# A change to a kernel

A Trainium2 kernel in Tile. Each change is traced through the code before it is run; then its result is given, and at the end why.

## The inputs

From the reference program:

~~~python
kernel_name = 'mk_vit_tower_d1_tok_img256_4c2545'
~~~

The reference program's inputs, by name, type and shape:

~~~text
x: float32 [16, 3, 512, 512]
L0_tok_W: float32 [256, 768]
L0_tok_b: float32 [256]
L0_attn_w_qkv: float32 [256, 768]
L0_attn_w_out: float32 [256, 256]
L0_attn_b_out: float32 [256]
L0_attn_kan_a: float32 [256]
L0_attn_kan_b: float32 [256]
L0_ffn_sW1: float32 [256, 256]
L0_ffn_sb1: float32 [256]
L0_ffn_sW2: float32 [256, 128]
L0_ffn_sb2: float32 [128]
L0_ffn_sW3: float32 [128, 256]
L0_ffn_sb3: float32 [256]
L0_ffn_eW1: float32 [4, 256, 128]
L0_ffn_eb1: float32 [4, 128]
L0_ffn_eW2: float32 [4, 128, 64]
L0_ffn_eb2: float32 [4, 64]
L0_ffn_eW3: float32 [4, 64, 256]
L0_ffn_eb3: float32 [4, 256]
L0_ffn_gW: float32 [256, 4]
L0_ffn_gb: float32 [4]
~~~

## The kernel

This version passes the check below. Parts that the changes do not touch are left out, as marked.

~~~python
from contextlib import ExitStack
import numpy as np
import concourse.bass as bass
import concourse.tile as tile
from concourse import mybir
from concourse._compat import with_exitstack
from concourse.bass import ds, ts
from concourse.masks import make_identity
FP = mybir.dt.float32
AF = mybir.ActivationFunctionType
ALU = mybir.AluOpType
AX = mybir.AxisListType
PSUM = bass.MemoryType.PSUM
DRAM = bass.MemoryType.DRAM
P = 128
E = 256
NPAIR = 4
HD = 32
N = 1024
NT = N // P
PD = 768
NKC = PD // P
NE = 4
EPS = 1e-5
SCALE = HD**-0.5
# ... lines 26 to 28 left out
INV_2PI = float(np.float32(1.0 / (2.0 * np.pi)))
# ... lines 30 to 33 left out
FPR = mybir.dt.float32r
# ... lines 35 to 40 left out
GS = 4
NW5 = 4 * (NE + 1)
PE, ACT, DVE, POOL, SP = "pe", "act", "dve", "pool", "sp"
GO = PE, None
LAG, LOAD, TABLE, PER_COLUMN, SWITCH, IDLE = 0.2, 4.5, 1.28, 1.0 / 600, 0.15, 0.3
PACES = ((0.42, 3), (0.70, 1.5), (0, 0))
@with_exitstack
def plain_path(ctx: ExitStack, tc: tile.TileContext, a: dict, out: bass.AP, verdict: bass.AP):
    nc = tc.nc
    xT = a["xT"]
    B = xT.shape[0]
    NG = N // P * 4
# ... lines 53 to 55 left out
    const = pool("const", 1)
# ... lines 57 to 70 left out
    smp = pool("smp", 1)
    big = pool("big", 2, PSUM)
# ... lines 73 to 75 left out
    def load(shape, src, name):
        t = const.tile(shape, FP, tag=name, name=name)
        nc.sync.dma_start(out=t, in_=src)
        return t
    def row_everywhere(src, n, name):
        return load([P, n], src.unsqueeze(0).to_broadcast([P, n]), name)
    def halves(src):
        return src.rearrange("(c p) e -> p c e", p=P)
    wt = load([P, NKC, E], halves(a["tok_wT"]), "wt")
    tokb = row_everywhere(a["tok_b"], E, "tokb")
    w_qkv = a["w_qkv"]
    wq = load([P, 2, E], halves(a["wq"]), "wq")
    wk = load([P, 2, E], halves(w_qkv[:, E : 2 * E]), "wk")
    wv = load([P, 2, E], halves(w_qkv[:, 2 * E :]), "wv")
    wo = load([P, 2, E], halves(a["w_out"]), "wo")
    bout = row_everywhere(a["b_out"], E, "bout")
    w1s = load([P, 2, 256], halves(a["sW1"]), "w1s")
    b1s = load([P, 2], a["sb1"].rearrange("(c p) -> p c", p=P), "b1s")
    w2s = load([P, 2, P], halves(a["sW2"]), "w2s")
    b2s = load([P, 1], a["sb2"].unsqueeze(1), "b2s")
    w3s = load([P, E], a["sW3"], "w3s")
    w1e = load([P, 2 * NE, P], a["eW1"].rearrange("e (c p) f -> p (e c) f", p=P), "w1e")
    b1e = load([P, NE], a["eb1"].rearrange("e p -> p e"), "b1e")
    w2e = load([P, NE, 64], a["eW2"].rearrange("e p f -> p e f"), "w2e")
    b2e = load([P, 2], a["eb2"].rearrange("(u s) p -> (s p) u", s=2), "b2e")
    w3e = load([P, 2, E], a["eW3"].rearrange("(u s) p f -> (s p) u f", s=2), "w3e")
    b3 = const.tile([NW5, E], FPR, tag="b3", name="b3")
    biases = ff2.tile([NW5, 2, E], FP, tag="e1", name="biases")
    half = load([NW5, 2], a["half"], "half")
    for i in range(4):
        nc.sync.dma_start(out=biases[ds((NE + 1) * i, NE), 0, :], in_=a["eb3"])
        nc.sync.dma_start(
            out=biases[ds((NE + 1) * i + NE, 1), 0, :], in_=a["sb3"].unsqueeze(0)
        )
    nc.vector.tensor_copy(b3, biases[:, 0, :])
    nc.vector.tensor_sub(biases[:, 1, :], biases[:, 0, :], b3.bitcast(FP))
    nc.vector.tensor_scalar(biases[:, 1, :], biases[:, 1, :], half[:, 1:2], None, ALU.mult)
    nc.vector.scalar_tensor_tensor(
        b3, b3.bitcast(FP), half[:, 0:1], biases[:, 1, :], ALU.mult, ALU.add
    )
    sel = const.tile([NW5, 2, P], FPR, tag="sel", name="sel")
# ... lines 117 to 124 stand in the diff
    nc.gpsimd.memset(quarter, 2**30)
    pack = load([P, PACK0 + 32], a["pack"], "pack")
    ident = const.tile([P, P], FP, tag="ident", name="ident")
    make_identity(nc, ident)
    coef = const.tile([P, 2, 2, 8], FP, tag="coef", name="coef")
    mixes = ff2.tile([P, 512], FP, tag="e2", name="mixes")
    kp, km, sign = (
        mixes[:, ts(i, 32)].rearrange("p (e f j) -> p e f j", e=2, f=2) for i in range(3)
    )
    nc.sync.dma_start(out=mixes[:, 0:32], in_=a["mix_p"])
    nc.sync.dma_start(out=mixes[:, 32:64], in_=a["mix_m"])
    nc.sync.dma_start(out=mixes[:, 64:96], in_=a["sign"].unsqueeze(0).to_broadcast([P, 32]))
    cos, sin = ([t[:, :, i, :] for t in (coef, kp, km)] for i in range(2))
    nc.vector.tensor_add(*cos)
    nc.vector.tensor_sub(*sin)
    nc.vector.tensor_mul(coef, coef, sign)
    mhalf = const.tile([P, 4], FP, tag="mhalf", name="mhalf")
    nc.gpsimd.memset(mhalf, -0.5)
    spare = const.tile([P, 2], FP, tag="spare", name="spare")
    nc.gpsimd.memset(spare, 0.0)
    health = const.tile([P, 2 * NPAIR * B], FP, tag="health", name="health")
    nc.gpsimd.memset(health, 0.0)
    v = const.tile([P, NT, NPAIR, 96], FP, tag="v", name="v")
    nc.gpsimd.memset(v[:, :, :, 32:64], 1.0)
    k4 = const.tile([P, 2, N], FPR, tag="k4", name="k4")
    aT = const.tile([P, 2, N], FP, tag="aT", name="aT")
    hnT = const.tile([P, 2, N], FP, tag="hnT", name="hnT")
    hT = const.tile([P, 2, 512], FP, tag="hT", name="hT")
    w5 = const.tile([NW5, 512], FPR, tag="w5", name="w5")
    bands = const.tile([P, 4, 4, NE + 1], FPR, tag="bands", name="bands")
    nc.gpsimd.memset(bands.bitcast(FP), 0.0)
    nc.gpsimd.memset(bands.bitcast(FP)[:, :, 0:2, NE : NE + 1], 1.0)
    clock = {e: 0.0 for e in (PE, ACT, DVE, POOL, SP)}
# ... lines 158 to 163 left out
    now = {"chain": 0, "bank": 0, "stream": 0, "table": None}
    locks = set()
    def put(engine, queue, cost, deps, key, action):
        queues[engine].setdefault(queue, []).append((cost, deps, key, action))
    def begin(engine, deps):
        if any(d not in done for d in deps):
            return None
        return max([clock[engine]] + [done[d] + LAG for d in deps])
    def side_tile(name):
        taken = chains[1 - now["chain"]]["bank"]
        i = now["bank"] = 1 - (now["bank"] if taken is None else taken)
        chains[now["chain"]]["bank"] = i
        return side.tile([P, 512], FP, tag=f"side{i}", name=name)
    def matmul(out, lhsT, rhs, start, stop):
        now["stream"] += max(rhs.shape[-1], P)
        nc.tensor.matmul(out=out, lhsT=lhsT, rhs=rhs, start=start, stop=stop)
    def transpose(out, in_):
        now["stream"] += P
        nc.tensor.transpose(out, in_, ident)
    def hold(key):
        yield lambda: key not in locks
        locks.add(key)
    def mark(*key):
        done[key] = chains[now["chain"]]["ready"]
    def step(c):
        ch = chains[c]
        now["chain"] = c
        ch["bank"] = None
        need = ch["need"]
        before = now["stream"]
        on = need[0] if isinstance(need, tuple) and need[0] in clock else None
# ... lines 195 to 199 left out
        while True:
            if ch["gen"] is None:
# ... lines 202 to 204 left out
                ch["gen"] = ch["gens"].pop(0)
# ... lines 206 to 210 left out
        if on == PE:
            took = PER_COLUMN * (now["stream"] - before) + SWITCH
            ch["due"] -= took
            ch["ready"] = clock[PE] = at + took
    def settle():
        for c, ch in enumerate(chains):
# ... lines 217 to 227 left out
    def wanting(engine):
        for c, ch in enumerate(chains):
# ... lines 230 to 232 left out
            if len(need) > 2 and now["table"] != need[2]:
                continue
            yield max(clock[engine], ch["ready"] + LAG), c
    def lay(engine, queue):
        cost, deps, key, action = queues[engine][queue].pop(0)
        at = begin(engine, deps)
        clock[engine] = at + cost
        done[key] = clock[engine]
        if engine == PE:
            for ch, (pace, most) in zip(chains, PACES):
                ch["due"] = min(ch["due"] + pace * cost, most)
        action()
    def heads(engine):
        for rank, (name, steps) in enumerate(queues[engine].items()):
            at = begin(engine, steps[0][1]) if steps else None
            if at is not None:
                yield at, rank, name
    def others(limit):
        soonest = None
        again = True
        while again:
            again = False
            soonest = None
            for engine in (SP, POOL, ACT, DVE):
# ... lines 257 to 272 left out
    def run():
        while True:
            soonest = others(clock[PE])
            fixed = min(heads(PE), default=None)
# ... lines 277 to 286 left out
            elif fixed and (soonest is None or fixed[0] <= max(soonest, clock[PE])):
                lay(PE, fixed[2])
# ... lines 289 to 296 left out
    def load_x(b, j):
        b, j = b + j // (N // XT), j % (N // XT)
        if b < B:
# ... lines 300 to 304 left out
            done["x", b, j] = max(clock[PE], clock[SP]) + LOAD
    def transposed_layernorm(h, dst):
        yield from hold("s1")
        st = smp.tile([P, 4, 6], FP, tag="st", name="st")
        mv = smp.tile([P, 4, 2], FP, tag="mv", name="mv")
        for t in range(4):
            yield DVE, 0.6
            nc.vector.bn_stats(out=st[:, t, :], in_=h[:, t, :])
            nc.vector.bn_aggr(out=mv[:, t, :], in_=st[:, t, :])
        yield POOL, 1.8
        rstd = smp.tile([P, 4], FP, tag="rstd", name="rstd")
        nc.gpsimd.tensor_scalar(rstd, mv[:, :, 1], EPS, None, ALU.add)
        nc.gpsimd.tensor_tensor(rstd, rstd, mhalf, ALU.pow)
        less = smp.tile([P, 4], FP, tag="less", name="less")
        nc.gpsimd.tensor_scalar(less, mv[:, :, 0], -1.0, None, ALU.mult)
        nc.gpsimd.tensor_tensor(less, less, rstd, ALU.mult)
        hn = ffp.tile([P, 4, E], FP, tag="s1", name="hn")
        for t in range(4):
            yield ACT, 0.59
            one = slice(t, t + 1)
            nc.scalar.activation(
                hn[:, t, :], h[:, t, :], AF.Identity, bias=less[:, one], scale=rstd[:, one]
            )
        for c in range(2):
            yield GO
            ps = side_tile("lnT")
# ... lines 331 to 335 left out
    def tokens(b, half):
# ... lines 337 to 340 left out
        for t in range(4):
            j = 4 * half + t
            yield "x", b, j
            yield GO
            ps = side_tile("tok")[:, 0:E]
# ... lines 346 to 355 left out
            yield DVE, 0.41
            nc.vector.tensor_add(h[:, t, :], ps, tokb)
        mark("tokens", b, half)
    def first_norm(b, half):
# ... lines 360 to 363 left out
        yield POOL, 2.4
        nc.gpsimd.tensor_tensor(
            h, h, bout.unsqueeze(1).to_broadcast([P, 4, E]), ALU.add
        )
    def keys(b, blk):
# ... lines 369 to 373 left out
        if "ud" not in st:
            st["ud"] = udp.tile([E, 2, 2, N], INT, tag="ud", name="ud")
        for rows in range(2):
            yield GO
            ps = side_tile("k")
            for c in range(2):
                matmul(
                    out=ps,
                    lhsT=wk[:, c, ts(rows, P)],
# ... lines 383 to 386 left out
            held = chains[now["chain"]]["bank"]
            yield DVE, 1.4
            chains[now["chain"]]["bank"] = held
            n = kup.tile([P, 512], INT, tag="n", name="turns")
            nc.vector.tensor_scalar(n, ps, INV_2PI, None, ALU.mult)
            nc.vector.scalar_tensor_tensor(ps, n, -TWO_PI_A, ps, ALU.mult, ALU.add)
            yield DVE, 1.4
            chains[now["chain"]]["bank"] = held
            for part in (TWO_PI_B, TWO_PI_C):
                nc.vector.scalar_tensor_tensor(ps, n, -part, ps, ALU.mult, ALU.add)
            yield DVE, 1.4
# ... lines 398 to 400 left out
            nc.vector.tensor_scalar(u, ps, INV_2PI_REST * 2.0**31, None, ALU.mult)
            nc.vector.scalar_tensor_tensor(ui, ps, INV_2PI * 2.0**31, u, ALU.mult, ALU.add)
            yield POOL, 1.05
            nc.gpsimd.tensor_tensor(uh, ui, quarter.to_broadcast([P, 512]), ALU.add)
            for i, x in enumerate((uh, ui)):
                nc.sync.dma_start(
                    out=st["ud"][ts(rows, P), i, :, ts(blk, 512)],
                    in_=x.unsqueeze(1).to_broadcast([P, 2, 512]),
                )
            done["rows", b, rows, blk] = chains[now["chain"]]["ready"] + LOAD
    def split(src, name):
        hi, lo = (
            rup.tile([P, 512], FPR, tag=tag, name=name + half)
            for tag, half in (("r", "hi"), ("u", "lo"))
        )
        nc.vector.tensor_copy(hi, src)
        nc.vector.tensor_sub(lo, src, hi.bitcast(FP))
        return hi.bitcast(FP), lo.bitcast(FP)
    def queries(b, rows):
# ... lines 420 to 422 left out
        if b >= 2:
            yield "q", 2 * NPAIR * (b - 1) - 1
        if rows == 0:
            st["qd"] = qdp.tile([2, E, N], FP, tag="qd", name="qd")
        for blk in range(2):
            yield GO
            ps = side_tile("q")
            for c in range(2):
                matmul(
                    out=ps,
                    lhsT=wq[:, c, ts(rows, P)],
                    rhs=hnT[:, c, ts(blk, 512)],
                    start=(c == 0),
                    stop=(c == 1),
                )
            yield DVE, 1.4
            for i, x in enumerate(split(ps, "q")):
                nc.sync.dma_start(out=st["qd"][i, ts(rows, P), ts(blk, 512)], in_=x)
# ... lines 441 to 447 stand in the diff
            yield GO
            ps = side_tile("v").rearrange("p (t e) -> p t e", t=2)
            for t in range(2):
                for c in range(2):
                    matmul(
                        out=ps[:, t, :],
                        lhsT=hnT[:, c, ts(t0 + t, P)],
                        rhs=wv[:, c, :],
                        start=(c == 0),
                        stop=(c == 1),
                    )
            yield ACT, 0.93
            src = ps.rearrange("p t (i s d) -> p t i s d", s=2, d=HD)
            for s in range(2):
                nc.scalar.copy(
                    v[:, ds(t0, 2), 0 : NPAIR - 1, ds(64 * s, HD)],
                    src[:, :, 0 : NPAIR - 1, s, :],
                )
            nc.scalar.copy(last[:, ds(t0, 2), :, :], src[:, :, NPAIR - 1, :, :])
# ... lines 467 to 473 stand in the diff
                v[:, :, NPAIR - 1, ds(64 * s, HD)], images[b]["last"][:, :, s, :]
            )
        mark("all values", b)
    def gate_weights(ps):
        shape = [P, 4, NE]
# ... lines 479 to 533 stand in the diff
        yield "norm", 2 * NPAIR * (b + 1) - 1
        st = images[b]
        for half in range(2):
            h = st["h", half]
            for pr in range(2):
                yield GO
                ps = side_tile("proj").rearrange("p (t e) -> p t e", e=E)
                for t in range(2):
                    for c in range(2):
                        matmul(
                            out=ps[:, t, :],
                            lhsT=aT[:, c, ts(4 * half + 2 * pr + t, P)],
                            rhs=wo[:, c, :],
                            start=(c == 0),
                            stop=(c == 1),
                        )
                yield DVE, 0.69
                hh = h[:, ds(2 * pr, 2), :]
                nc.vector.tensor_add(hh, ps, hh)
            mark("projected", b, half)
    def gates(b, half, hT):
        yield "projected", b, half
# ... lines 556 to 572 stand in the diff
        feed(2, rest(first, weights, chains[now["chain"]]["ready"]))
    def rest(first, gen, at):
        chains[2]["ready"] = max(chains[2]["ready"], at)
        yield first
        yield from gen
    def networks(b, half, hT):
        yield from hold("networks")
        def hidden(lhsT, name):
            ps = side_tile(name)
            for c in range(2):
                matmul(
                    out=ps,
                    lhsT=lhsT(c),
                    rhs=hT[:, c, :],
# ... lines 587 to 590 left out
        def first_of_expert(e):
            yield GO
# ... lines 593 to 595 left out
            nc.scalar.activation(e1, ps, AF.Relu, bias=b1e[:, e : e + 1])
            return e1
        def second_of_experts(u, e1):
            yield GO
            ps = side_tile("e2p")
# ... lines 601 to 609 left out
            t = ff2.tile([P, 512], FP, tag="e2", name="e2")
            nc.scalar.activation(t, ps, AF.Relu, bias=b2e[:, u : u + 1])
            return t
        def weigh_experts(u, t):
            yield GO
            wb = side_tile("wb")
            matmul(out=wb, lhsT=sel[:, u, :], rhs=w5, start=True, stop=True)
            yield DVE, 0.69
# ... lines 618 to 620 left out
        for m in range(2):
            yield GO
            ps = hidden(lambda c, m=m: w1s[:, c, ts(m, P)], "s1p")
            yield ACT, 0.68
            nc.scalar.activation(s1[:, m, :], ps, AF.Relu, bias=b1s[:, m : m + 1])
        e1 = [(yield from first_of_expert(0))]
        yield GO
        ps = side_tile("s2p")
# ... lines 629 to 638 left out
        s2 = ffp.tile([P, 512], FP, tag="s2", name="s2")
        nc.scalar.activation(s2, ps, AF.Relu, bias=b2s)
        e1.append((yield from first_of_expert(1)))
        yield lambda: "bands" not in locks
        chains[now["chain"]]["ready"] = max(ch["ready"] for ch in (chains[now["chain"]], chains[2]))
        yield GO
        ps = side_tile("wT")
        for t in range(4):
            transpose(
                ps[0:NW5, ts(t, P)],
                bands.bitcast(FP)[:, t, :, :].rearrange("p i e -> p (i e)"),
            )
        locks.remove("gates")
        yield ACT, 0.57
        nc.scalar.copy(w5, ps[0:NW5, :])
        e2 = [(yield from second_of_experts(0, e1))]
        e1 = [(yield from first_of_expert(2))]
        yield from weigh_experts(0, e2[0])
        e1.append((yield from first_of_expert(3)))
        e2.append((yield from second_of_experts(1, e1)))
        yield from weigh_experts(1, e2[1])
        h = images[b]["h", half]
# ... lines 661 to 681 stand in the diff
            nc.vector.tensor_add(hh, ps, hh)
        nc.sync.dma_start(
            out=out[b, ts(half, 512), :].rearrange("(t p) e -> p t e", p=P), in_=h
        )
        mark("written", b, half)
        locks.remove("networks")
    total = B * NG
    w_tiles = {}
    sources = {}
    def rows_of(g):
        b, g = divmod(g, NG)
        return [("rows", b, g // (NG // 2), blk) for blk in range(2)]
    def load_waves(g, j):
        def action():
            w = w_tiles[g, j] = wp.tile([P, N], INT, tag="w", name="w")
            ud = images[g // NG]["ud"]
            src = ud[ds(8 * (g % NG) + 4 * j, 4)].rearrange("e f i n -> (e f i) n")
# ... lines 699 to 705 stand in the diff
            t = sources[p] = srcp.tile([P, 2, 512], INT, tag="src", name="src")
            ud = images[p // NPAIR]["ud"]
            rows = ud[ts(p % NPAIR, 64), :, 0, :].rearrange(
                "(g j r e) f n -> j r g e f n", j=2, r=2, e=2
            )
            for j in range(2):
                for blk in range(2):
                    for r in range(2):
                        nc.sync.dma_start(
                            out=t[ds(64 * j + 32 * blk, 32), r, :],
                            in_=rows[j, r, :, :, :, ts(blk, 512)],
                        )
            done["angles", p] = done["source", p] + LOAD
        deps = rows_of(8 * p) + ([("spread", 8 * p - 1)] if p > 0 else [])
        put(SP, "source", 0.6, deps, ("source", p), action)
    def spread_waves(g):
        def action():
            w = w_tiles[g, 2] = fp.tile([P, N], INT, tag="f", name="f")
# ... lines 724 to 728 left out
        deps = [("angles", g // 8)] + ([("red", (g - GS) // 2)] if g >= GS else [])
        put(DVE, "spread", 1.36, deps, ("spread", g), action)
    def turn_waves(g, j):
        def action():
            w = w_tiles[g, j]
            f = lane[:, j // 2 : j // 2 + 1]
            nc.gpsimd.tensor_tensor(w, w, f.to_broadcast([P, N]), ALU.mult)
        dep = ("loaded", g, j) if j < 2 else ("spread", g)
        put(POOL, "turn", 1.9, [dep], ("turn", g, j), action)
    def sine(g, j, change):
        def action():
            now["table"] = AF.Sin
            w = w_tiles[g, j]
            x = w_tiles[g, j] = w.bitcast(FP)
            nc.scalar.activation(x, w, AF.Sin, scale=TURN * 2.0**-32)
        put(ACT, "fixed", 1.05 + change, [("turn", g, j)], ("sine", g, j), action)
    kan = {}
    red = {}
    bigs = []
# ... lines 748 to 774 stand in the diff
        def action():
            if k == 0:
                rows_of_pair[p] = redp.tile([P, 512], FP, tag="red", name="red")
            for i in range(2):
                prod = red.pop(2 * q + i)
                for r in range(2):
                    nc.tensor.matmul(
                        out=rows_of_pair[p][ts(2 * i + r, 32), :],
                        lhsT=pack[:, ds(PACK0 - 8 * (k % 2) - k // 2, 32)],
                        rhs=prod[:, ts(r, 512)],
                        start=(k == 0),
                        stop=(k == 3),
                    )
        deps = [("prod", 2 * q), ("prod", 2 * q + 1)]
        if k == 0 and p > 0:
            deps.append(("keys", p - 1))
        put(PE, "fixed", 1.0, deps, ("red", q), action)
    def finish_keys(p):
        def action():
            kd = rows_of_pair["k", p] = kdp.tile([2, HD, 2, N], FP, tag="kd", name="kd")
            for i, x in enumerate(split(rows_of_pair.pop(p), "k")):
                for c in range(4):
                    for blk in range(2):
                        nc.sync.dma_start(
                            out=kd[i, ts(c, 8), :, ts(blk, 512)].rearrange("d s n -> (d s) n"),
                            in_=x[ds(32 * c + 16 * blk, 16), :],
                        )
            done["kd", p] = done["keys", p] + LOAD
        deps = [("red", 4 * p + 3)] + ([("k4", p - 2)] if p > 1 else [])
        put(DVE, "keys", 1.4, deps, ("keys", p), action)
    def stack_keys(p):
        def action():
            src = rows_of_pair.pop(("k", p)).rearrange("i d s n -> (i d) s n")
# ... lines 808 to 814 stand in the diff
        p, qb = divmod(att, 2)
        b, i = divmod(p, NPAIR)
        def action():
            q4 = bands_of_queries[att] = q4p.tile([P, 2, 512], FPR, tag="q4", name="q4")
            for j in range(2):
                src = images[b]["qd"][j, ts(i, 64), ts(qb, 512)]
                for x in range(2):
                    nc.sync.dma_start(
                        out=q4.bitcast(FP)[ds(64 * j + HD * x, HD), :, :],
# ... lines 824 to 879 stand in the diff
        rc = {}
        def reciprocal(half):
            def action():
                if half == 0:
# ... lines 884 to 890 stand in the diff
                nc.vector.tensor_mul(
                    aT[ds(64 * (i % 2) + HD * s, HD), i // 2, ts(qb, 512)],
                    acc[0][ds(96 * s, HD), :],
                    rc[0][ds(HD + HD * s, HD), :],
                )
            deps = [("reciprocal", att, 1)]
            if i == 0 and b > 0:
                deps.append(("projected", b - 1, 1))
            put(DVE, "norm", 0.69, deps, ("divide", att, s), action)
        def check():
            nc.vector.scalar_tensor_tensor(
                rc[0], rc[0], 1.0, acc[0], ALU.mult, ALU.add, accum_out=health[:, att : att + 1]
            )
        for half in range(2):
            reciprocal(half)
        for s in range(2):
            divide(s)
        put(DVE, "norm", 0.76, [("divide", att, 1)], ("norm", att), check)
    RI = NG // GS
    ATT = 2 * NPAIR * B
    def feed(c, *gens):
        chains[c]["gens"] += gens
    for name in ("prod", "keys", "norm", "spread"):
        queues[DVE][name] = []
# ... lines 915 to 918 left out
    for b in range(B):
        feed(0, queries(b, 0), queries(b, 1))
# ... lines 921 to 927 left out
        for half in range(2):
            late = half and b == B - 1
            dst = hnT[:, :, 0:512] if late else hT
# ... lines 931 to 936 left out
                spread_waves(g)
            turn_waves(g, j)
        times_fast(g)
    for p in range(total // 8):
        load_source(p)
        finish_keys(p)
        stack_keys(p)
    for att in range(ATT):
        stack_queries(att)
        normalize(att)
    for rd in range(B * RI + 2):
# ... lines 948 to 971 stand in the diff
    worst = smp.tile([P, 1], FP, tag="ve", name="worst")
    nc.vector.tensor_reduce(worst, health, AX.X, ALU.min)
    now["chain"] = 0
    ps = side_tile("okT")
    nc.tensor.transpose(ps[0:1, 0:P], worst, ident)
    every = smp.tile([1, 1], FP, tag="gs", name="every")
    nc.vector.tensor_reduce(
        every,
        ps[0:1, HD : 3 * HD],
        AX.X,
        ALU.min,
    )
    nc.vector.tensor_scalar(verdict, every, -1.0, 1.0, ALU.mult, ALU.add)
@with_exitstack
def general_path(
# ... lines 987 to 1008 left out
    gW: bass.AP,
    gb: bass.AP,
# ... lines 1011 to 1013 left out
):
    nc = tc.nc
    B = xT.shape[0]
# ... lines 1017 to 1019 left out
    const = pool("const", 1)
# ... lines 1021 to 1033 left out
    smp = pool("smp", 2)
    big = pool("big", 2, PSUM)
    redp = pool("redp", 1, PSUM)
    avp = pool("avp", 2, PSUM)
    def load(shape, src, name):
        t = const.tile(shape, FP, tag=name, name=name)
        nc.sync.dma_start(out=t, in_=src)
        return t
    def row_everywhere(src, n, name):
        return load([P, n], src.unsqueeze(0).to_broadcast([P, n]), name)
    wt = load([P, NKC, E], tok_wT.rearrange("(c p) e -> p c e", p=P), "wt")
    tokb = row_everywhere(tok_b, E, "tokb")
    wq = const.tile([P, 2, NPAIR, P], FP, tag="wq", name="wq")
    nc.gpsimd.memset(wq, 0.0)
    for c in range(2):
        for side in range(2):
            nc.sync.dma_start(
                out=wq[:, c, :, ds(64 * side, HD)],
                in_=w_qkv[ts(c, P), 0:E].rearrange(
                    "p (i s d) -> p i s d", s=2, d=HD
# ... lines 1054 to 1058 left out
    bout = row_everywhere(b_out, E, "bout")
# ... lines 1060 to 1062 left out
    b2s = load([P, 1], sb2.unsqueeze(1), "b2s")
    w3s = load([P, E], sW3, "w3s")
    b3s = row_everywhere(sb3, E, "b3s")
    w1e = load([P, 2 * NE, P], eW1.rearrange("e (c p) f -> p (e c) f", p=P), "w1e")
    b1e = load([P, NE], eb1.rearrange("e p -> p e"), "b1e")
    w2e = load([P, NE, 64], eW2.rearrange("e p f -> p e f"), "w2e")
    b2e = load([64, NE], eb2.rearrange("e p -> p e"), "b2e")
    w3e = const.tile([65, NE, E], FP, tag="w3e", name="w3e")
    nc.sync.dma_start(out=w3e[0:64], in_=eW3.rearrange("e p f -> p e f"))
    nc.sync.dma_start(out=w3e[64:65], in_=eb3.unsqueeze(0))
    gw = load([P, 2, NE], gW.rearrange("(c p) e -> p c e", p=P), "gw")
    gbr = row_everywhere(gb, NE, "gbr")
# ... lines 1075 to 1077 left out
    ident = const.tile([P, P], FP, tag="ident", name="ident")
    make_identity(nc, ident)
    mhalf = const.tile([P, NT], FP, tag="mhalf", name="mhalf")
    nc.gpsimd.memset(mhalf, -0.5)
    coef = const.tile([P, 2, P], FP, tag="coef", name="coef")
# ... lines 1083 to 1086 left out
    nc.vector.tensor_add(coef[:, :, 0:64], kp[:, :, 0:64], km[:, :, 0:64])
    nc.vector.tensor_sub(coef[:, :, 64:P], kp[:, :, 64:P], km[:, :, 64:P])
    v_aug = const.tile([P, NT, NPAIR, 96], FP, tag="v", name="v")
    nc.gpsimd.memset(v_aug[:, :, :, 32:64], 1.0)
    def big_tile(name):
        return big.tile([P, 1024], FP, tag="big", name=name)
    def load_x(b, j):
        t = xp.tile([P, NKC, XT], FP, tag="x", name="x")
        nc.gpsimd.dma_start(
            out=t,
            in_=xT[ds(b, 1), :, ts(j, XT)].rearrange("o (c p) n -> p (o c) n", p=P),
        )
        return t
    def layernorm_T(h, dst):
        st = smp.tile([P, NT, 6], FP, tag="st", name="st")
        mv = smp.tile([P, NT, 2], FP, tag="mv", name="mv")
        for t in range(NT):
            nc.vector.bn_stats(out=st[:, t, :], in_=h[:, t, :])
            nc.vector.bn_aggr(out=mv[:, t, :], in_=st[:, t, :])
        ve = smp.tile([P, NT], FP, tag="ve", name="ve")
        nc.vector.tensor_scalar(ve, mv[:, :, 1], EPS, None, ALU.add)
        rstd = smp.tile([P, NT], FP, tag="rstd", name="rstd")
        nc.gpsimd.tensor_tensor(rstd, ve, mhalf, ALU.pow)
        for g in range(2):
            ps = big_tile("lnT").rearrange("p (c t n) -> p c t n", c=2, t=4)
            for k in range(4):
                t = 4 * g + k
                hn = hnp.tile([P, E], FP, tag="hn", name="hn")
                nc.vector.tensor_scalar(
# ... lines 1116 to 1119 left out
                    ALU.subtract,
                    ALU.mult,
# ... lines 1122 to 1132 left out
            ps = big_tile("tok").rearrange("p (t e) -> p t e", e=E)
# ... lines 1134 to 1207 left out
        ps = big_tile("q")
        for blk in range(2):
# ... lines 1210 to 1217 left out
        nc.scalar.activation(q, ps, AF.Copy, scale=SCALE)
# ... lines 1219 to 1224 left out
    def kan_group(pr, g):
# ... lines 1226 to 1229 left out
        ps = big_tile("kan")
        for blk in range(2):
# ... lines 1232 to 1239 left out
        prod = prp.tile([P, N], FP, tag="prod", name="prod")
        nc.vector.tensor_mul(prod, ps, fast)
        row = 64 * (g // 4) + 8 * (g % 4)
        for blk in range(2):
# ... lines 1244 to 1251 left out
        for blk in range(2):
# ... lines 1253 to 1255 left out
    def largest_scores(pr):
        q, k = pr["q"], pr["k"]
        nm = smp.tile([P, 2, NT], FP, tag="nm", name="nm")
        for t in range(NT):
            for s in range(2):
                rows = slice(64 * s, 64 * s + HD)
# ... lines 1262 to 1273 left out
        ps = big_tile("nmT")
# ... lines 1275 to 1283 left out
    def attend(pr, qb, kcs):
        q, k, v, i = pr["q"], pr["k"], pr["st"]["v"], pr["i"]
        if kcs[0] == 0:
            pr["av"] = avp.tile([P, 512], FP, tag="av", name="av")
        av = pr["av"]
        for kc in kcs:
            ps = big_tile("sT")
            for s in range(2):
                rows = slice(64 * s, 64 * s + HD + 1)
# ... lines 1293 to 1299 left out
            es = esp.tile([P, 1024], FP, tag="es", name="es")
# ... lines 1301 to 1322 left out
    def gate_weights(hT):
        shape = [P, NT, NE]
        ps = big_tile("gate")[:, 0 : NT * NE].rearrange("p (t e) -> p t e", e=NE)
# ... lines 1326 to 1334 left out
        def small(name, sh=shape):
            return smp.tile(sh, FP, tag=name, name=name)
        def over_experts(t):
            return t.unsqueeze(2).to_broadcast(shape)
# ... lines 1339 to 1347 left out
        def divide_by_sum(x):
            s = small("gs", [P, NT])
            nc.vector.tensor_reduce(s, x, AX.X, ALU.add)
            nc.vector.reciprocal(s, s)
            nc.vector.tensor_mul(x, x, over_experts(s))
        p = exp_less_max(g, "gp")
        divide_by_sum(p)
        rank = small("rank")
        nc.vector.memset(rank, 0.0)
        beat = small("beat")
        for o in range(NE):
            for lo, hi, op in ((0, o, ALU.is_gt), (o + 1, NE, ALU.is_ge)):
                if lo < hi:
                    part = [P, NT, hi - lo]
# ... lines 1362 to 1375 left out
    def stage_mlp(b, st):
# ... lines 1377 to 1389 left out
        hT = ffp.tile([P, 2, N], FP, tag="hT", name="hT")
# ... lines 1391 to 1393 left out
        for blk in range(2):
# ... lines 1395 to 1414 left out
            s2 = ffp.tile([P, 512], FP, tag="s2", name="s2")
# ... lines 1416 to 1432 left out
            for e0 in range(0, NE, 2):
# ... lines 1434 to 1443 left out
                e2 = ffp.tile([65, 2, 512], FP, tag="e2", name="e2")
                nc.gpsimd.memset(e2[64:65], 1.0)
                ps = big_tile("e2p")
                for j in range(2):
# ... lines 1448 to 1455 left out
                    nc.scalar.activation(
# ... lines 1457 to 1459 left out
                        bias=b2e[:, e : e + 1],
# ... lines 1461 to 1487 left out
    with tc.For_i(0, B, 1) as b:
        st = stage_tokens(b)
        for i in range(NPAIR):
            pr = start_pair(st, i)
# ... lines 1492 to 1513 left out
def _kan_layout(kan_a, kan_b):
# ... lines 1515 to 1517 left out
    first = np.block([[b_hi, a_hi], [a_hi, b_lo]])
    second = np.block([[b_lo, a_lo], [a_lo, b_hi]])
    outs = []
    for blk in (first, second):
# ... lines 1522 to 1544 left out
    for blk in _kan_layout(kan_a, kan_b):
# ... lines 1546 to 1568 left out
def kernel(**inputs):
# ... lines 1570 to 1604 left out
        nc.dram_tensor(k, v.shape, mybir.dt.from_np(v.dtype), kind="ExternalInput").ap()
        for k, v in arrays.items()
    ]
    shape = (given["x"].shape[0], N, E)
# ... lines 1609 to 1613 left out
~~~

## The check

Each version is built for the chip and then run in the instruction-level simulator with its race detector on. The run must end, and the outputs must be finite and agree with the reference within bounds. A version can fail by a data race, a semaphore race, a deadlock, NaN or inf, wrong values, a read of memory that it has not written, or a refusal by the build. The simulator fills memory that was never written with NaN and refuses most reads of bytes that still belong to an earlier tile. Tile gives a tile its slot at its first write; tiles of one tag take their slots in the order in which the code first writes them, while other ready work may be reordered; a deadlock over slots is found when the kernel is built.

## Change 1, to the kernel above

~~~diff
--- before.py
+++ after.py
@@ -117,8 +117,16 @@
     ones = ff2.tile([NW5, 2, P], FP, tag="e2", name="ones")
     nc.sync.dma_start(out=ones, in_=a["sel"])
     nc.vector.tensor_copy(sel, ones)
-    gw = load([P, 2, NE], halves(a["gW"]), "gw")
-    gbr = row_everywhere(a["gb"], NE, "gbr")
+    gw = const.tile([P, 2, 32], FP, tag="gw", name="gw")
+    gb = const.tile([P, 1], FP, tag="gb", name="gb")
+    nc.gpsimd.memset(gw, 0.0)
+    nc.gpsimd.memset(gb, 0.0)
+    nc.sync.dma_start(out=gw[:, :, 0:NE], in_=halves(a["gW"]))
+    for t in range(4):
+        nc.sync.dma_start(out=gb[ds(32 * t, NE), :], in_=a["gb"].unsqueeze(1))
+    later = const.tile([P, 4, NE], FP, tag="later", name="later")
+    for e in range(NE):
+        nc.gpsimd.memset(later[:, :, e : e + 1], float(NE - 1 - e))
     lane = const.tile([P, 2], INT, tag="lane", name="lane")
     nc.sync.dma_start(out=lane, in_=a["waves"])
     quarter = const.tile([P, 1], INT, tag="quarter", name="quarter")
@@ -441,7 +449,7 @@
         done["queries", b, rows] = chains[now["chain"]]["ready"] + LOAD
     def values(b):
         if b > 0:
-            yield "av", 2 * NPAIR * b - 3, NT - 1
+            yield "av", 2 * NPAIR * b - 3, NT // 2 - 1
             yield "all values", b - 1
         last = images[b]["last"] = kup.tile([P, NT, 2, HD], FP, tag="last", name="last")
         for t0 in range(0, NT, 2):
@@ -467,7 +475,7 @@
         mark("values", b)
     def last_values(b):
         if b > 0:
-            yield "av", 2 * NPAIR * b - 1, NT - 1
+            yield "av", 2 * NPAIR * b - 1, NT // 2 - 1
         yield POOL, 0.84
         for s in range(2):
             nc.gpsimd.tensor_copy(
@@ -479,55 +487,51 @@
         def small(name, sh=shape):
             return smp.tile(sh, FP, tag=name, name=name)
         def over_experts(t):
-            return t.unsqueeze(2).to_broadcast(shape)
-        g = small("g")
-        nc.vector.tensor_add(g, ps, gbr.unsqueeze(1).to_broadcast(shape))
-        def less_max(x, name):
-            m = small("gm", [P, 4])
-            nc.vector.tensor_reduce(m, x, AX.X, ALU.max)
-            e = small(name)
-            nc.vector.tensor_sub(e, x, over_experts(m))
-            return e
-        def divide_by_sum(x):
-            s = small("gs", [P, 4])
-            nc.vector.tensor_reduce(s, x, AX.X, ALU.add)
-            nc.vector.reciprocal(s, s)
-            nc.vector.tensor_mul(x, x, over_experts(s))
-        p = less_max(g, "gp")
+            return t.to_broadcast(shape)
+        m = small("gm", [P, 4])
+        nc.vector.tensor_reduce(m, ps, AX.X, ALU.max)
+        p = small("gp")
+        nc.vector.tensor_sub(p, ps, over_experts(m.unsqueeze(2)))
         yield ACT, 0.22, AF.Exp
         nc.scalar.activation(p, p, AF.Exp)
-        yield DVE, 1.0
-        divide_by_sum(p)
-        yield DVE, 1.5
-        w = less_max(p, "gwt")
+        yield DVE, 1.9
+        s = small("gs", [P, 4])
+        nc.vector.tensor_reduce(s, p, AX.X, ALU.add)
+        nc.vector.reciprocal(s, s)
+        nc.vector.tensor_mul(p, p, over_experts(s.unsqueeze(2)))
+        nc.vector.tensor_reduce(m, p, AX.X, ALU.max)
+        over = small("over", [P, 4, NE, NE])
+        for d in range(1, NE):
+            nc.vector.tensor_tensor(
+                over[:, :, d, 0 : NE - d], p[:, :, 0 : NE - d], p[:, :, d:NE], ALU.is_ge
+            )
+        yield POOL, 1.8
+        w = small("gwt")
+        nc.gpsimd.tensor_tensor(w, p, over_experts(m.unsqueeze(2)), ALU.subtract)
         rank = small("rank")
-        nc.vector.memset(rank, 0.0)
-        beat = small("g")
-        for o in range(NE):
-            yield DVE, 1.2
-            for lo, hi, op in ((0, o, ALU.is_gt), (o + 1, NE, ALU.is_ge)):
-                if lo < hi:
-                    part = [P, 4, hi - lo]
-                    nc.vector.tensor_tensor(
-                        beat[:, :, lo:hi],
-                        p[:, :, o : o + 1].to_broadcast(part),
-                        p[:, :, lo:hi],
-                        op,
-                    )
-                    nc.vector.tensor_add(
-                        rank[:, :, lo:hi], rank[:, :, lo:hi], beat[:, :, lo:hi]
-                    )
-        nc.vector.tensor_scalar(rank, rank, 1.5, None, ALU.is_lt)
+        nc.gpsimd.tensor_copy(rank, later)
+        for d in range(1, NE):
+            first, second = rank[:, :, 0 : NE - d], rank[:, :, d:NE]
+            ahead = over[:, :, d, 0 : NE - d]
+            nc.gpsimd.tensor_tensor(second, second, ahead, ALU.add)
+            nc.gpsimd.tensor_tensor(first, first, ahead, ALU.subtract)
         yield ACT, 0.22, AF.Exp
         nc.scalar.activation(w, w, AF.Exp)
-        yield DVE, 2.0
-        nc.vector.tensor_mul(w, w, rank)
-        divide_by_sum(w)
-        yield DVE, 2.5
+        yield POOL, 0.5
+        nc.gpsimd.tensor_scalar(rank, rank, 1.5, None, ALU.is_lt)
+        nc.gpsimd.tensor_tensor(w, w, rank, ALU.mult)
+        yield DVE, 0.36
+        nc.vector.tensor_reduce(s, w, AX.X, ALU.add)
+        nc.vector.reciprocal(s, s)
+        yield POOL, 0.22
+        nc.gpsimd.tensor_tensor(w, w, over_experts(s.unsqueeze(2)), ALU.mult)
+        yield DVE, 0.2
+        both = w.unsqueeze(2).to_broadcast([P, 4, 2, NE])
         hi = bands[:, :, 0:2, 0:NE]
-        nc.vector.tensor_copy(hi, w.unsqueeze(2).to_broadcast([P, 4, 2, NE]))
-        nc.vector.tensor_sub(
-            bands[:, :, 2:4, 0:NE], w.unsqueeze(2).to_broadcast([P, 4, 2, NE]), hi.bitcast(FP)
+        nc.vector.tensor_copy(hi, both)
+        yield POOL, 0.25
+        nc.gpsimd.tensor_tensor(
+            bands[:, :, 2:4, 0:NE], both, hi.bitcast(FP), ALU.subtract
         )
         locks.remove("bands")
     def project(b):
@@ -556,17 +560,25 @@
         yield from hold("gates")
         yield from transposed_layernorm(images[b]["h", half], hT)
         yield GO
-        ps = side_tile("gate")[:, 0 : 4 * NE].rearrange("p (t e) -> p t e", e=NE)
-        for t in range(4):
-            for c in range(2):
-                matmul(
-                    out=ps[:, t, :],
-                    lhsT=hT[:, c, ts(t, P)],
-                    rhs=gw[:, c, :],
+        ps = side_tile("gate")[:, 0:P]
+        for c in range(2):
+            for t in range(4):
+                nc.tensor.matmul(
+                    out=ps[ts(t, 32), :],
+                    lhsT=gw[:, c, :],
+                    rhs=hT[:, c, ts(t, P)],
                     start=(c == 0),
                     stop=(c == 1),
                 )
-        yield DVE, 0.7
+        now["stream"] += 3 * P
+        yield ACT, 0.25
+        rows = smp.tile([P, P], FP, tag="rows", name="rows")
+        nc.scalar.activation(rows, ps, AF.Identity, bias=gb)
+        yield GO
+        ps = side_tile("gateT")[:, 0:P]
+        transpose(ps, rows)
+        ps = ps.rearrange("p (t e) -> p t e", e=32)[:, :, 0:NE]
+        yield DVE, 0.4
         locks.add("bands")
         weights = gate_weights(ps)
         first = next(weights)
@@ -661,21 +673,16 @@
         for pr in range(2):
             yield GO
             ps = side_tile("e3p").rearrange("p (t e) -> p t e", e=E)
+            parts = ((s2, w3s), (e2[0], w3e[:, 0, :]), (e2[1], w3e[:, 1, :]), (w5, b3))
             for t in range(2):
-                tok = ts(2 * pr + t, P)
-                parts = (
-                    (s2[:, tok], w3s),
-                    (w5[:, tok], b3),
-                    (e2[0][:, tok], w3e[:, 0, :]),
-                    (e2[1][:, tok], w3e[:, 1, :]),
-                )
-                for i, (lhsT, rhs) in enumerate(parts):
+                for i in range(4):
+                    lhsT, rhs = parts[3 - i if t else i]
                     matmul(
                         out=ps[:, t, :],
-                        lhsT=lhsT,
+                        lhsT=lhsT[:, ts(2 * pr + t, P)],
                         rhs=rhs,
                         start=(i == 0),
-                        stop=(i == len(parts) - 1),
+                        stop=(i == 3),
                     )
             yield DVE, 0.69
             hh = h[:, ds(2 * pr, 2), :]
@@ -699,7 +706,7 @@
             nc.sync.dma_start(out=w, in_=src.unsqueeze(1).to_broadcast([16, 8, N]))
             done["loaded", g, j] = done["load", g, j] + LOAD
         old = g - NW // 2
-        deps = rows_of(g) + ([("mix", old)] if old >= 0 else [])
+        deps = rows_of(g) + ([("mix", old // 2)] if old >= 0 else [])
         put(SP, "waves", 0.1, deps, ("load", g, j), action)
     def load_source(p):
         def action():
@@ -748,27 +755,29 @@
     def big_deps(key):
         bigs.append(key)
         return [bigs[-3]] if len(bigs) > 2 else []
-    def mix(g):
+    def mix(q):
         def action():
-            ps = kan[g] = big.tile([P, N], FP, tag="big", name="kan")
-            for j in range(2):
-                w = w_tiles.pop((g, j))
-                for blk in range(2):
-                    for r in range(2):
-                        nc.tensor.matmul(
-                            out=ps[ds(64 * j + 32 * blk, 32), ts(r, 512)],
-                            lhsT=coef[ts(r, 64)].rearrange("p e f j -> p (e f j)"),
-                            rhs=w[ts(r, 64), ts(blk, 512)],
-                            start=True,
-                            stop=True,
-                        )
-        deps = [("sine", g, 0), ("sine", g, 1)] + big_deps(("prod", g))
-        put(PE, "fixed", 1.0, deps, ("mix", g), action)
+            for g in (2 * q, 2 * q + 1):
+                ps = kan[g] = big.tile([P, N], FP, tag="big", name="kan")
+                for j in range(2):
+                    w = w_tiles.pop((g, j))
+                    for blk in range(2):
+                        for r in range(2):
+                            nc.tensor.matmul(
+                                out=ps[ds(64 * j + 32 * blk, 32), ts(r, 512)],
+                                lhsT=coef[ts(r, 64)].rearrange("p e f j -> p (e f j)"),
+                                rhs=w[ts(r, 64), ts(blk, 512)],
+                                start=True,
+                                stop=True,
+                            )
+        deps = [("sine", 2 * q + i, j) for i in range(2) for j in range(2)]
+        deps += big_deps(("prod", 2 * q)) + big_deps(("prod", 2 * q + 1))
+        put(PE, "fixed", 2.0, deps, ("mix", q), action)
     def times_fast(g):
         def action():
             w = red[g] = w_tiles.pop((g, 2))
             nc.vector.tensor_mul(w, kan.pop(g), w)
-        put(DVE, "prod", 1.22, [("mix", g), ("sine", g, 2)], ("prod", g), action)
+        put(DVE, "prod", 1.22, [("mix", g // 2), ("sine", g, 2)], ("prod", g), action)
     rows_of_pair = {}
     def add_up(q):
         p, k = divmod(q, 4)
@@ -808,7 +817,7 @@
             for j in range(2):
                 nc.sync.dma_start(out=k4.bitcast(FP)[ts(j, 64), :, :], in_=src)
             done["stacked", p] = done["k4", p] + LOAD
-        deps = [("kd", p)] + ([("score", 2 * p - 1, NT - 1)] if p > 0 else [])
+        deps = [("kd", p)] + ([("score", 2 * p - 1, NT // 2 - 1)] if p > 0 else [])
         put(SP, "keys", 0.2, deps, ("k4", p), action)
     bands_of_queries = {}
     def stack_queries(att):
@@ -824,56 +833,59 @@
                         in_=src.rearrange("(s d) n -> d s n", s=2),
                     )
             done["q4", att] = done["q", att] + LOAD
-        deps = [("queries", b, i // 2)] + ([("score", att - 2, NT - 1)] if att > 1 else [])
+        deps = [("queries", b, i // 2)] + ([("score", att - 2, NT // 2 - 1)] if att > 1 else [])
         put(SP, "queries", 0.3, deps, ("q", att), action)
     scores = {}
     exps = {}
     acc = {}
-    def score(att, kc):
+    def score(att, n):
         def action():
             q4 = bands_of_queries[att]
-            ps = scores[kc] = big.tile([P, 1024], FP, tag="big", name="sT")
-            for s in range(2):
-                nc.tensor.matmul(
-                    out=ps[:, ts(s, 512)],
-                    lhsT=k4[:, s, ts(kc, P)],
-                    rhs=q4[:, s, :],
-                    start=True,
-                    stop=True,
-                )
-        deps = [("stacked", att // 2), ("q4", att)] + big_deps(("exp", att, kc))
-        put(PE, "fixed", 0.5, deps, ("score", att, kc), action)
+            for kc in (2 * n, 2 * n + 1):
+                ps = scores[kc] = big.tile([P, 1024], FP, tag="big", name="sT")
+                for s in range(2):
+                    nc.tensor.matmul(
+                        out=ps[:, ts(s, 512)],
+                        lhsT=k4[:, s, ts(kc, P)],
+                        rhs=q4[:, s, :],
+                        start=True,
+                        stop=True,
+                    )
+        deps = [("stacked", att // 2), ("q4", att)]
+        deps += big_deps(("exp", att, 2 * n)) + big_deps(("exp", att, 2 * n + 1))
+        put(PE, "fixed", 0.95, deps, ("score", att, n), action)
     def exponential(att, kc):
         def action():
             now["table"] = AF.Exp
             es = exps[kc] = esp.tile([P, 1024], FP, tag="es", name="es")
             nc.scalar.activation(es, scores.pop(kc), AF.Exp, scale=SCALE)
-        deps = [("score", att, kc)]
+        deps = [("score", att, kc // 2)]
         old = att * NT + kc - 3
         if old >= 0:
-            deps.append(("av", *divmod(old, NT)))
+            deps.append(("av", old // NT, old % NT // 2))
         put(ACT, "fixed", 1.03, deps, ("exp", att, kc), action)
-    def weigh(att, kc):
+    def weigh(att, n):
         p = att // 2
         def action():
-            if kc == 0:
+            if n == 0:
                 acc[0] = avp.tile([P, 512], FP, tag="av", name="av")
-            es = exps.pop(kc)
-            for s in range(2):
-                nc.tensor.matmul(
-                    out=acc[0][ts(s, 64), :],
-                    lhsT=v[:, kc, p % NPAIR, ds(HD * s, 64)],
-                    rhs=es[:, ts(s, 512)],
-                    start=(kc == 0),
-                    stop=(kc == NT - 1),
-                )
-        deps = [("exp", att, kc)]
-        if kc == 0:
+            for kc in (2 * n, 2 * n + 1):
+                es = exps.pop(kc)
+                for s in range(2):
+                    nc.tensor.matmul(
+                        out=acc[0][ts(s, 64), :],
+                        lhsT=v[:, kc, p % NPAIR, ds(HD * s, 64)],
+                        rhs=es[:, ts(s, 512)],
+                        start=(kc == 0),
+                        stop=(kc == NT - 1),
+                    )
+        deps = [("exp", att, 2 * n), ("exp", att, 2 * n + 1)]
+        if n == 0:
             b, i = divmod(p, NPAIR)
             deps.append(("all values" if i == NPAIR - 1 else "values", b))
             if att > 0:
                 deps.append(("norm", att - 1))
-        put(PE, "fixed", 0.88, deps, ("av", att, kc), action)
+        put(PE, "fixed", 1.75, deps, ("av", att, n), action)
     def normalize(att):
         p, qb = divmod(att, 2)
         b, i = divmod(p, NPAIR)
@@ -884,7 +896,7 @@
                     rc[0] = kup.tile([P, 512], FP, tag="rc", name="rc")
                 part = ts(half, 256)
                 nc.vector.reciprocal(rc[0][:, part], acc[0][:, part])
-            deps = [("av", att, NT - 1)]
+            deps = [("av", att, NT // 2 - 1)]
             put(DVE, "norm", 1.75, deps, ("reciprocal", att, half), action)
         def divide(s):
             def action():
@@ -948,24 +960,26 @@
         groups = range(GS * rd, min(GS * rd + GS, total))
         att = rd - 2
         attends = 0 <= att < ATT
-        for n, g in enumerate(groups):
-            for j in range(3):
-                sine(g, j, TABLE if n == j == 0 else 0.0)
-            mix(g)
-            if n == 2:
-                add_up(g // 2 - 1)
+        for g in groups[::2]:
+            first = g == groups[0]
+            for i, j in ((0, 0), (0, 1), (1, 0), (1, 1), (0, 2), (1, 2)):
+                sine(g + i, j, TABLE if first and i == j == 0 else 0.0)
+            mix(g // 2)
+        if groups:
+            add_up(groups[0] // 2)
         def table():
             now["table"] = AF.Exp
             nc.scalar.activation(spare[:, 1:2], spare[:, 0:1], AF.Exp)
         put(ACT, "fixed", TABLE, [], ("table", rd), table)
-        for n in range(NT + 2):
-            if attends and n < NT:
+        for n in range(NT // 2 + 1):
+            if attends and n < NT // 2:
                 score(att, n)
-                exponential(att, n)
-            if n == 3 and groups:
+                for kc in (2 * n, 2 * n + 1):
+                    exponential(att, kc)
+            if n == 1 and groups:
                 add_up(groups[0] // 2 + 1)
-            if attends and n > 1:
-                weigh(att, n - 2)
+            if attends and n > 0:
+                weigh(att, n - 1)
     with tc.manual_schedule():
         run()
     nc.vector.tensor_scalar(health, health, SUM_MAX, None, ALU.is_le)
~~~

### Trace

1. The hunks, in order.
 - Setup: `gw` becomes [P,2,32], zeroed and then filled. `gb` is [P,1], replacing `gbr`. `later` is new, holding 3,2,1,0 per token.
 - `values`, `last_values`: the "av" key's last index goes from 7 to `NT // 2 - 1` = 3.
 - `gate_weights`: ranking is rewritten, partly on Pool, with a new `smp` tag "over"; tag "g" goes.
 - `gates`: logits are computed transposed into four 32-partition strips of one side bank, biased into `rows`, then transposed back.
 - `networks`: the order of the four e3p parts changes.
 - `load_waves`, `mix`, `times_fast`: mix is keyed by pair.
 - `stack_keys`, `stack_queries`, `score`, `exponential`, `weigh`, `normalize`: keyed by pairs of key chunks.
 - The round loop: new order of sines, mixes, add_ups, scores and weighs.

2. Setup bytes. `gw` is memset whole, then `gw[:, :, 0:NE]` is loaded, so columns 4 to 31 hold 0. `gb` is memset whole, and partitions 0-3, 32-35, 64-67 and 96-99 get the bias. `later` is filled by four memsets covering e = 0..3. Memset and load overlap on the same tiles, and Tile orders that write-after-write. No printed line still reads `gbr` in `plain_path`. Growth is about 1 KiB per partition; the total cannot be formed from the printed lines.

3. Gate matmuls. Is it a fault that four groups are open in one bank? With c = 0, t = 0..3 each start at `ps[ts(t, 32), :]`, then c = 1 accumulates. Each output is 32 partitions by 128 columns, in quadrant t. The Trainium skill's PSUM page says a start clears bits only over the bank and the quadrants written, and that groups in different quadrants of one bank are independent. Operands are K = 128, M = 32, N = 128, all at row tile 0, so no two row tiles meet in the bank. The sums stand.

4. Layout. Row 32t+e holds expert e for tokens 128t..128t+127. All 128 rows are written (the padding rows are 0), so `rows` is fully written by ACT, with `bias=gb` per partition matching 32t+e. `transpose(ps, rows)` puts token n on partition n and 32t+e on the column; `e=32` and `[:, :, 0:NE]` give [P,4,4]. This is the shape `gate_weights` expects.

5. Does another chain overwrite the gate banks? `side_tile` avoids the other chain's `bank`. "gate" is read in the following ACT step and "gateT" in the following DVE step. There `first = next(weights)` issues both PSUM reads, the max reduce and `tensor_sub(p, ps, ...)`, before its first yield. No later statement reads `ps`. Tile's tracking orders reuse of the slot after these readers.

6. Ranking. `over[:, :, d, 0:NE-d]` holds p_i >= p_{i+d}; d = 0 and the tails stay unwritten. Are they read? Pool reads `over[:, :, d, 0 : NE - d]` for d = 1..3 only, exactly the written part. Take p = (.4,.3,.2,.1): rank starts 3,2,1,0. d = 1 adds 1 to entries 1..3 and subtracts 1 from 0..2, giving 2,2,1,1. d = 2 gives 1,1,2,2; d = 3 gives 0,1,2,3. With all p equal every comparison is 1, so the result is again 0,1,2,3, the same tie rule as the old is_ge/is_gt pair. `is_lt 1.5` keeps two experts.

7. Pool operands. `p`, `m`, `w`, `rank`, `over`, `s`, `bands` are all SBUF, so the rule that GpSimd cannot touch PSUM is kept. Each Pool operation reads and writes the same partitions on one core, so the warning about cores running apart does not bite; cross-engine handoffs carry Tile's waits. `hi` is written by DVE before Pool subtracts it, and the "bands" lock is removed only after that. The "gates" lock is released after the bands transposes, so the next gate cannot start the same `smp` tags early. `bands` is read by TensorE as FP, through the bitcast.

8. e3p. t = 0 runs s2, e2[0], e2[1], w5; t = 1 runs `parts[3 - i]`: w5, e2[1], e2[0], s2. Each lhsT is [K,512] sliced to 128 tokens, and every pairing is kept. The t = 1 start clears the bank's bits after t = 0 is complete; data stays. All four products are still added once for each t.

9. Mix pairs and `big`. For q = 0 the big_deps are empty; q = 1 gets prod 0 and prod 1. `big` has two buffers: groups 2, 3 follow prods 0, 1. Could a load wait on a mix that needs it? Load g waits on mix of `(g - NW // 2) // 2`, needing groups up to g - NW//2 + 1. That is below g whenever NW//2 is at least 2. `NW` is on a left-out line. A one-group allowance would be a cycle at g = 1, but nothing printed indicates it.

10. Scores and exps, PE order: score0, score1, add_up, weigh0, score2, weigh1, score3, weigh2, weigh3. exp3 has old = 0 and needs weigh0, which needs exps 0 and 1: fine. score2 needs exps 2 and 3; weigh0 precedes it. exp5 needs weigh1, before score3. exp7 has old = 4 and needs weigh2, which follows score3 and needs exps 4 and 5. The next head's exp0 needs weigh2 and exp1 needs weigh3. Each edge points backwards. A reuse distance of three es tiles is kept or exceeded, since pair av covers the old chunk.

11. Transition into scores: with bigs ending in prods g0..g3, exp0 gets prod g2 and exp1 gets prod g3, the two current occupants. Back to mix: exps 6 and 7 are the occupants. add_up of the first pair now comes after both mixes; it needs prods 0 and 1, and mix 1 already required them. Spread 4 needs red 0, which belongs to the earlier round, so no loop forms. red 1 is queued after score1; rd without attention has neither score nor weigh and still emits add_up at n = 1, since the loop runs n = 0..4.

12. Key names. `score(..., 3)` is used by `stack_keys` and `stack_queries`, `av(..., 3)` by `normalize`, `values` and `last_values`, and `mix(g // 2)` by `times_fast`. Every printed consumer has the new index, so no wait names a key that is never set. Accumulation keeps `start=(kc == 0)` and `stop=(kc == NT - 1)` with kc running 0..7.

13. Weighing. No fault follows from the printed lines. The riskiest new access is the four-strip gate accumulation in one bank, closed by `out=ps[ts(t, 32), :]` giving each group its own quadrant. Remaining doubt lies in `NW`, the space total and the hidden scheduler lines. The forecast is that the run ends with agreeing outputs.

Verdict before the run: it passes the check (chance of passing: 83 in 100).

### Result

The version passed the check. It also gave the right result on a Trainium2 chip.

## Why change 1 passed

A near version was refused by the build:

~~~text
AssertionError: tensor_tensor on nc.gpsimd: max with in0 dt.float32, in1 dt.float32 and out dt.float32 has no Pool-engine datapath: with a floating-point out the Pool engine runs only pow, or add, subtract and mult on floating-point inputs (neuron-cc: NCC_IBIR766 "the Pool engine only supports pow/add/subtract/mult for float TensorTensor", or NCC_IXCG966 / NCC_IXCG083 when in0 is a 32- or 64-bit integer); use nc.vector.tensor_tensor
  line 215, in step: ch["need"] = next(ch["gen"])
  line 592, in rest: yield from gen
  line 510, in gate_weights: nc.gpsimd.tensor_tensor(w, p, over_experts(fold(p, "gm", ALU.max)), ALU.subtract)
[cut]
~~~

From that version to this one:

~~~diff
--- before.py
+++ after.py
@@ -489,10 +489,4 @@
         def over_experts(t):
             return t.to_broadcast(shape)
-        def fold(x, name, op):
-            two = small("g2", [P, 4, 2])
-            nc.gpsimd.tensor_tensor(two, x[:, :, 0:2], x[:, :, 2:4], op)
-            one = small(name, [P, 4, 1])
-            nc.gpsimd.tensor_tensor(one, two[:, :, 0:1], two[:, :, 1:2], op)
-            return one
         m = small("gm", [P, 4])
         nc.vector.tensor_reduce(m, ps, AX.X, ALU.max)
@@ -501,32 +495,35 @@
         yield ACT, 0.22, AF.Exp
         nc.scalar.activation(p, p, AF.Exp)
-        yield DVE, 0.36
+        yield DVE, 1.9
         s = small("gs", [P, 4])
         nc.vector.tensor_reduce(s, p, AX.X, ALU.add)
         nc.vector.reciprocal(s, s)
-        yield POOL, 0.9
-        nc.gpsimd.tensor_tensor(p, p, over_experts(s.unsqueeze(2)), ALU.mult)
+        nc.vector.tensor_mul(p, p, over_experts(s.unsqueeze(2)))
+        nc.vector.tensor_reduce(m, p, AX.X, ALU.max)
+        over = small("over", [P, 4, NE, NE])
+        for d in range(1, NE):
+            nc.vector.tensor_tensor(
+                over[:, :, d, 0 : NE - d], p[:, :, 0 : NE - d], p[:, :, d:NE], ALU.is_ge
+            )
+        yield POOL, 1.8
         w = small("gwt")
-        nc.gpsimd.tensor_tensor(w, p, over_experts(fold(p, "gm", ALU.max)), ALU.subtract)
+        nc.gpsimd.tensor_tensor(w, p, over_experts(m.unsqueeze(2)), ALU.subtract)
+        rank = small("rank")
+        nc.gpsimd.tensor_copy(rank, later)
+        for d in range(1, NE):
+            first, second = rank[:, :, 0 : NE - d], rank[:, :, d:NE]
+            ahead = over[:, :, d, 0 : NE - d]
+            nc.gpsimd.tensor_tensor(second, second, ahead, ALU.add)
+            nc.gpsimd.tensor_tensor(first, first, ahead, ALU.subtract)
         yield ACT, 0.22, AF.Exp
         nc.scalar.activation(w, w, AF.Exp)
-        yield POOL, 2.4
-        rank = small("rank")
-        nc.gpsimd.tensor_copy(rank, later)
-        beat = small("g")
-        for d in range(1, NE):
-            over = beat[:, :, 0 : NE - d]
-            first, second = rank[:, :, 0 : NE - d], rank[:, :, d:NE]
-            nc.gpsimd.tensor_tensor(over, p[:, :, 0 : NE - d], p[:, :, d:NE], ALU.is_ge)
-            nc.gpsimd.tensor_tensor(second, second, over, ALU.add)
-            nc.gpsimd.tensor_tensor(first, first, over, ALU.subtract)
-        yield POOL, 0.9
+        yield POOL, 0.5
         nc.gpsimd.tensor_scalar(rank, rank, 1.5, None, ALU.is_lt)
         nc.gpsimd.tensor_tensor(w, w, rank, ALU.mult)
-        s = fold(w, "gs", ALU.add)
-        yield DVE, 0.18
+        yield DVE, 0.36
+        nc.vector.tensor_reduce(s, w, AX.X, ALU.add)
         nc.vector.reciprocal(s, s)
         yield POOL, 0.22
-        nc.gpsimd.tensor_tensor(w, w, over_experts(s), ALU.mult)
+        nc.gpsimd.tensor_tensor(w, w, over_experts(s.unsqueeze(2)), ALU.mult)
         yield DVE, 0.2
         both = w.unsqueeze(2).to_broadcast([P, 4, 2, NE])
@@ -677,7 +674,8 @@
             yield GO
             ps = side_tile("e3p").rearrange("p (t e) -> p t e", e=E)
-            parts = ((w5, b3), (s2, w3s), (e2[0], w3e[:, 0, :]), (e2[1], w3e[:, 1, :]))
-            for i, (lhsT, rhs) in enumerate(parts):
-                for t in range(2):
+            parts = ((s2, w3s), (e2[0], w3e[:, 0, :]), (e2[1], w3e[:, 1, :]), (w5, b3))
+            for t in range(2):
+                for i in range(4):
+                    lhsT, rhs = parts[3 - i if t else i]
                     matmul(
                         out=ps[:, t, :],
@@ -685,5 +683,5 @@
                         rhs=rhs,
                         start=(i == 0),
-                        stop=(i == len(parts) - 1),
+                        stop=(i == 3),
                     )
             yield DVE, 0.69
~~~

The change moves part of the gate ranking to the Pool engine, and the build accepts only some operations there. The near version folded the maximum on Pool, with `nc.gpsimd.tensor_tensor(two, x[:, :, 0:2], x[:, :, 2:4], op)` and `op` = `ALU.max`, called from `fold(p, "gm", ALU.max)`. The message gives the rule: for a floating-point output, Pool runs only pow, or add, subtract and mult on floating-point inputs.

This version keeps the maximum on VectorE with `nc.vector.tensor_reduce(m, p, AX.X, ALU.max)`. It also moves the comparison there: `nc.vector.tensor_tensor(` with `ALU.is_ge` writes `over`. In the near version `is_ge` ran on Pool after the refused line; by the message's list it would likely have been refused too (not run). Every remaining Pool `tensor_tensor` in `gate_weights` is an add, subtract or mult; `is_lt` stands in a `tensor_scalar`, another instruction, which the build accepted.

The near version also interleaved the e3p groups: both `t` halves share one 2 KiB bank, and the start for `t` = 1 came between the first group's start and its later products. By the PSUM page that start clears the first group's bits, so its next matmul overwrites. The build stopped first, so this was not run. Now `for t in range(2):` is outermost and each group finishes before the next starts.

The trace in hindsight. The forecast was right. Step 8 closes the e3p bank risk by the group order, and step 3 the gate bank by quadrants. Step 7 checks that Pool's operands lie in SBUF, that cores do not cross, and the handoffs and locks; it does not test the operations against Pool's list, the point on which the near version fell. Step 9 reasons correctly from the printed lines but leaves `NW` open, since it stands on a left-out line; the result settles it, along with the space total and the hidden scheduler lines. Step 10's "exp3 has old = 0 and needs weigh0" recounts correctly for `att` = 0: 3 - 3 = 0, pair 0; its "next head" is the next `att`, one query half of a pair of heads.

To carry over. When elementwise work moves from VectorE to Pool, check each floating-point `tensor_tensor` operation against pow, add, subtract and mult, as well as the operands' memory. When matmul loops over one PSUM bank are reordered, check that one group ends before another on the same quadrants starts.
